# A change to a kernel

A Trainium2 kernel in raw Bass for eight cores. Each change is traced through the code before it is run; then its result is given, and at the end why.

## The inputs

From the reference program:

~~~python
kernel_name = 'mk_rec_standalone_d1_rec_r8_d2cd60'
_drawn_inputs = setup_inputs
def setup_inputs(seed: int=0):
    np.random.seed(seed)
    _w = jnp.asarray
    def _rec_inputs():
        import jax
        import jax.numpy as jnp
        _rk = jax.random.key(seed)
        r_inputs = -7.10856e-05 + 0.999911 * jax.random.normal(jax.random.fold_in(_rk, 1), (2048, 128, 128), jnp.float32)
        return r_inputs
    r_inputs = _rec_inputs()
    def _L0_rec_setup():
        import jax, jax.numpy as jnp
        import numpy as np
        BS, F, E = (512, 128, 128)
        A, NH = (128, 2)
        key = jax.random.key(seed)
        ks = jax.random.split(key, 12)
        s = 0.02
        return {'inputs': jax.random.normal(ks[0], (BS, F, E), dtype=jnp.float32), 'unary_w': jax.random.normal(ks[1], (NH, E), dtype=jnp.float32) * s, 'unary_b': jax.random.normal(ks[2], (NH,), dtype=jnp.float32) * s, 'wq_w': jax.random.normal(ks[3], (A, E), dtype=jnp.float32) * s, 'wq_b': jax.random.normal(ks[4], (A,), dtype=jnp.float32) * s, 'wk_w': jax.random.normal(ks[5], (A, E), dtype=jnp.float32) * s, 'wk_b': jax.random.normal(ks[6], (A,), dtype=jnp.float32) * s, 'wv_w': jax.random.normal(ks[7], (A, E), dtype=jnp.float32) * s, 'wv_b': jax.random.normal(ks[8], (A,), dtype=jnp.float32) * s, 'res_w': jax.random.normal(ks[9], (E, E), dtype=jnp.float32) * s, 'res_b': jax.random.normal(ks[10], (E,), dtype=jnp.float32) * s}
    _L0_rec_all = _L0_rec_setup()
    _L0_rec_in = {k: v for k, v in _L0_rec_all.items() if k in ('unary_w', 'unary_b', 'wq_w', 'wq_b', 'wk_w', 'wk_b', 'wv_w', 'wv_b', 'res_w', 'res_b')}
    del _L0_rec_all
    return {'r_inputs': r_inputs, 'L0_rec_unary_w': _L0_rec_in['unary_w'], 'L0_rec_unary_b': _L0_rec_in['unary_b'], 'L0_rec_wq_w': _L0_rec_in['wq_w'], 'L0_rec_wq_b': _L0_rec_in['wq_b'], 'L0_rec_wk_w': _L0_rec_in['wk_w'], 'L0_rec_wk_b': _L0_rec_in['wk_b'], 'L0_rec_wv_w': _L0_rec_in['wv_w'], 'L0_rec_wv_b': _L0_rec_in['wv_b'], 'L0_rec_res_w': _L0_rec_in['res_w'], 'L0_rec_res_b': _L0_rec_in['res_b']}
def setup_inputs(seed=0):
    import zlib
    import numpy as np
    out = dict(_drawn_inputs(seed))
    spreads = {}
    factors = {'L0_rec_unary_b': 200.0,
     'L0_rec_wq_w': 8.0,
     'L0_rec_wq_b': 8.0,
     'L0_rec_wk_w': 8.0,
     'L0_rec_wk_b': 8.0}
    for name, (base, spread) in spreads.items():
        noise = np.random.default_rng([zlib.crc32(name.encode()), seed]).standard_normal(out[name].shape)
        drawn = base * np.exp(spread * noise) if base else spread * noise
        out[name] = jnp.asarray(drawn.astype(out[name].dtype))
    for name, factor in factors.items():
        out[name] = (out[name] * factor).astype(out[name].dtype)
    return out
~~~

## The kernel

This version passes the check below.

~~~python
from contextlib import ExitStack
import concourse.bass as bass
from concourse import mybir
F32 = mybir.dt.float32
F32R = mybir.dt.float32r
ALU = mybir.AluOpType
ACT = mybir.ActivationFunctionType
AX = mybir.AxisListType
CORES = 8
GROUP = 4
SPAN = 8
QUERY, KEY = 0, 1
def attention_kernel(nc, x, w_qk, w_vru, b_qk, b_vru, out):
    GROUPS, E, _, F = x.shape
    A = w_qk.shape[2]
    VRU = w_vru.shape[1]
    VR = 2 * A
    NH = VRU - VR
    DPH = A // NH
    FH = F // NH
    N = NH * FH
    SPAN_BS = SPAN * GROUP
    INV_SQRT = float(DPH) ** -0.5
    assert NH == 2 and F == E == A == N == 128 and GROUPS % SPAN == 0
    assert INV_SQRT == 0.125
    def exists(t):
        return 0 <= t < GROUPS
    def wait(eng, sem, value):
        if value > 0:
            eng.wait_ge(sem, value)
    with ExitStack() as ctx:
        def sb(name, shape, dtype=F32):
            return ctx.enter_context(nc.sbuf_tensor(name, shape, dtype))
        BANK = 512
        def bank(name, banks=1):
            return ctx.enter_context(nc.psum_tensor(name, [128, banks * BANK], F32))
        def sem(name):
            return ctx.enter_context(nc.semaphore(name))
        X_RING, SPLIT_RING, VR_RING, QK_RING, V_RING, ATTN_RING, OUT_RING = 6, SPAN + 3, SPAN + 6, 3, 4, 4, 2
        ident = sb("ident", [128, 128])
        wqk = sb("wqk", [E, 2, A])
        wqk_hi = sb("wqk_hi", [E, 2, A], F32R)
        wqk_lo = sb("wqk_lo", [E, 2, A], F32R)
        wvru = sb("wvru", [E, VRU])
        wvru_hi = sb("wvru_hi", [E, VRU], F32R)
        wvru_lo = sb("wvru_lo", [E, VRU], F32R)
        w_mean = sb("w_mean", [E, 2, NH, DPH])
        bqk = sb("bqk", [A, NH, 2])
        b_centred = sb("b_centred", [A, 2])
        bvru = sb("bvru", [F, VRU])
        x_in = sb("x_in", [E, X_RING, GROUP, F])
        x_hi = sb("x_hi", [E, SPLIT_RING, GROUP, F], F32R)
        x_lo = sb("x_lo", [E, SPLIT_RING, GROUP, F], F32R)
        xsum = sb("xsum", [E, 2, NH, SPAN_BS])
        offset = sb("offset", [A, 2, NH, SPAN_BS])
        vr = sb("vr", [F, VR_RING, 2 * NH, GROUP, DPH])
        v = sb("v", [N, V_RING, NH, GROUP, DPH])
        qk = sb("qk", [128, QK_RING, 2, GROUP, NH + 1, FH])
        neg_max = sb("neg_max", [N, 2, NH, GROUP])
        row_sum = sb("row_sum", [N, 2, NH, GROUP])
        row_inv = sb("row_inv", [N, 2, NH, GROUP])
        attn = sb("attn", [N, ATTN_RING, NH, GROUP, N])
        attn_t = sb("attn_t", [N, 2, GROUP, NH, N])
        o_sb = sb("o_sb", [F, OUT_RING, GROUP, A])
        u_logit = sb("u_logit", [F, 2, SPAN_BS, NH])
        u_neg_max = sb("u_neg_max", [SPAN_BS, NH])
        u_exp = sb("u_exp", [SPAN_BS, NH, F])
        u_sum = sb("u_sum", [SPAN_BS, NH])
        u_inv = sb("u_inv", [SPAN_BS, NH])
        u_soft = sb("u_soft", [SPAN_BS, NH, NH, FH])
        unary = sb("unary", [N, 2, NH, SPAN_BS])
        vru_banks = bank("vru_banks", 2)
        qk_bank = bank("qk_bank")
        s_banks = bank("s_banks", NH)
        t_bank = bank("t_bank")
        o_bank = bank("o_bank")
        span_bank = bank("span_bank")
        x_loaded = [sem(f"x_loaded{r}") for r in range(X_RING)]
        qk_crossed = [sem(f"qk_crossed{r}") for r in range(QK_RING)]
        v_crossed = [sem(f"v_crossed{r}") for r in range(V_RING)]
        out_stored = [sem(f"out_stored{r}") for r in range(OUT_RING)]
        wvru_loaded, bvru_loaded, qk_weights_loaded = sem("wvru_loaded"), sem("bvru_loaded"), sem("qk_weights_loaded")
        ident_zeroed, ident_ready = sem("ident_zeroed"), sem("ident_ready")
        constant_step = sem("constant_step")
        wvru_hi_ready, wvru_lo_ready, constants_ready = sem("wvru_hi_ready"), sem("wvru_lo_ready"), sem("constants_ready")
        hi_ready, lo_ready = sem("hi_ready"), sem("lo_ready")
        xsum_ready = sem("xsum_ready")
        mean_ready, offset_ready = sem("mean_ready"), sem("offset_ready")
        vru_ready, vru_copied = sem("vru_ready"), sem("vru_copied")
        qk_ready, qk_copied = sem("qk_ready"), sem("qk_copied")
        s_ready = sem("s_ready")
        max_ready, exp_done = sem("max_ready"), sem("exp_done")
        inv_ready = sem("inv_ready")
        attn_ready, attn_share_ready = sem("attn_ready"), sem("attn_share_ready")
        attn_t_ready, attn_t_copied = sem("attn_t_ready"), sem("attn_t_copied")
        o_ready, o_copied = sem("o_ready"), sem("o_copied")
        u_turned, u_max_ready = sem("u_turned"), sem("u_max_ready")
        u_exp_done = sem("u_exp_done")
        u_inv_ready, u_soft_ready = sem("u_inv_ready"), sem("u_soft_ready")
        unary_turned, unary_copied = sem("unary_turned"), sem("unary_copied")
        DMA = 16
        CONSTANTS = 4
        SHARED = 2
        FIRST = -SPAN - 1
        LAST = GROUPS + 4
        def span(t):
            return t // SPAN + 1
        def lanes(t):
            return slice(t % SPAN * GROUP, (t % SPAN + 1) * GROUP)
        def half(i):
            return slice(i * 64, (i + 1) * 64)
        def value_banks(u, pair):
            return s_banks if u < SPAN and pair == 1 else vru_banks
        def score_banks(c):
            return vru_banks if late(c) and c % 2 == 1 else s_banks
        def shared(c):
            return c >= GROUPS - SHARED
        def late(c):
            return c + 2 >= GROUPS - SPAN
        block = ctx.enter_context(nc.Block())
        @block.sync
        def _(sp):
            def load(t):
                sp.dma_start(x_in[:, t % X_RING, :, :], x[t]).then_inc(x_loaded[t % X_RING], DMA)
            def token_values(t):
                sp.wait_ge(vru_copied, 2 * t + 2)
                wait(sp, o_ready, t - V_RING + 1)
                for g in range(NH):
                    for h in range(NH):
                        sp.dma_start(v[half(h), t % V_RING, g, :, :],
                                     vr[half(g), t % VR_RING, h, :, :]).then_inc(v_crossed[t % V_RING], DMA)
            sp.dma_start(wvru[:, :], w_vru).then_inc(wvru_loaded, DMA)
            load(0)
            sp.dma_start(bvru[:, :], b_vru.partition_broadcast(F)).then_inc(bvru_loaded, DMA)
            for t in range(1, 4):
                load(t)
            sp.dma_start(wqk[:, :, :], w_qk).then_inc(qk_weights_loaded, DMA)
            sp.dma_start(bqk[:, :, :], b_qk).then_inc(qk_weights_loaded, DMA)
            for t in range(4, X_RING):
                load(t)
            for s in range(FIRST, LAST + 1):
                e, ahead = s - 5, s + SPAN + X_RING
                if exists(e):
                    sp.wait_ge(o_copied, e + 1)
                    sp.dma_start(out[e], o_sb[:, e % OUT_RING, :, :]).then_inc(out_stored[e % OUT_RING], DMA)
                if exists(s):
                    sp.wait_ge(qk_copied, 2 * s + 2)
                    sp.dma_start(qk[half(0), s % QK_RING, :, :, 1, :],
                                 qk[half(1), s % QK_RING, :, :, 0, :]).then_inc(qk_crossed[s % QK_RING], DMA)
                    sp.dma_start(qk[half(1), s % QK_RING, :, :, 1, :],
                                 qk[half(0), s % QK_RING, :, :, 2, :]).then_inc(qk_crossed[s % QK_RING], DMA)
                if exists(s - 1):
                    token_values(s - 1)
                if ahead >= X_RING and exists(ahead):
                    sp.wait_ge(lo_ready, ahead - X_RING + 1)
                    sp.wait_ge(xsum_ready, ahead - X_RING + 1)
                    load(ahead)
            for r in range(OUT_RING):
                sp.wait_ge(out_stored[r], DMA * ((GROUPS - 1 - r) // OUT_RING + 1))
        @block.gpsimd
        def _(pool):
            nc.gpsimd.memset(ident[:, :], 0.0).then_inc(ident_zeroed, 1)
            pool.wait_ge(ident_zeroed, 1)
            nc.gpsimd.affine_select(out=ident[:, :], in_=ident[:, :], compare_op=ALU.not_equal, fill=1.0,
                                    base=0, pattern=[[-1, 128]], channel_multiplier=1).then_inc(ident_ready, 1)
            def low_part(a):
                pool.wait_ge(hi_ready, a + 1)
                nc.gpsimd.tensor_tensor(x_lo[:, a % SPLIT_RING, :, :], x_in[:, a % X_RING, :, :],
                                        x_hi[:, a % SPLIT_RING, :, :].bitcast(F32), ALU.subtract).then_inc(lo_ready, 1)
            def weights(c):
                if c % SPAN == 0:
                    pool.wait_ge(unary_copied, span(c))
                for g in range(NH - shared(c)):
                    pool.wait_ge(inv_ready, 2 * c + g + 1)
                    for b in range(GROUP):
                        at = c % SPAN * GROUP + b
                        last = nc.gpsimd.tensor_scalar(
                            attn[:, c % ATTN_RING, g, b, :], attn[:, c % ATTN_RING, g, b, :],
                            row_inv[:, c % 2, g, b:b + 1], unary[:, c // SPAN % 2, g, at:at + 1], ALU.mult, ALU.add)
                    last.then_inc(attn_ready, 1)
            for s in range(FIRST, LAST):
                if exists(s + SPAN + 1):
                    low_part(s + SPAN + 1)
                if exists(s - 2):
                    weights(s - 2)
        @block.scalar
        def _(act):
            def high_part(a):
                wait(act, qk_ready, 2 * (a - SPLIT_RING) + 2)
                act.wait_ge(x_loaded[a % X_RING], DMA * (a // X_RING + 1))
                nc.scalar.copy(x_hi[:, a % SPLIT_RING, :, :], x_in[:, a % X_RING, :, :]).then_inc(hi_ready, 1)
            def attn_t_copy(d, pair):
                act.wait_ge(attn_t_ready, 2 * d + pair + 1)
                nc.scalar.copy(attn_t[:, d % 2, 2 * pair:2 * pair + 2, :, :].rearrange("p b g n -> p (b g n)"),
                               t_bank[:, :]).then_inc(attn_t_copied, 1)
            def exponentials(c, g):
                act.wait_ge(max_ready, 2 * c + g + 1)
                for b in range(GROUP):
                    last = nc.scalar.activation(
                        attn[:, c % ATTN_RING, g, b, :], score_banks(c)[:, g * BANK + b * N:g * BANK + (b + 1) * N], ACT.Exp,
                        bias=neg_max[:, c % 2, g, b:b + 1], scale=1.0, accum_out=row_sum[:, c % 2, g, b:b + 1])
                last.then_inc(exp_done, 1)
            for s in range(FIRST, LAST):
                a, c, t = s + SPAN + 1, s - 2, s - 3
                if exists(t - 1):
                    attn_t_copy(t - 1, 1)
                if exists(a):
                    high_part(a)
                if exists(c):
                    exponentials(c, 0)
                if exists(t):
                    attn_t_copy(t, 0)
                if exists(c):
                    exponentials(c, 1)
                if s % SPAN == 0 and exists(s):
                    act.wait_ge(u_max_ready, span(s))
                    for h in range(NH):
                        nc.scalar.activation(u_exp[:, h, :], span_bank[0:SPAN_BS, h * F:(h + 1) * F], ACT.Exp,
                                             bias=u_neg_max[:, h:h + 1], scale=1.0,
                                             accum_out=u_sum[:, h:h + 1]).then_inc(u_exp_done, 1)
        @block.vector
        def _(dve):
            dve.wait_ge(wvru_loaded, DMA)
            nc.vector.tensor_copy(wvru_hi[:, :], wvru[:, :]).then_inc(wvru_hi_ready, 1)
            dve.wait_ge(wvru_hi_ready, 1)
            nc.vector.tensor_tensor(wvru_lo[:, :], wvru[:, :], wvru_hi[:, :].bitcast(F32), ALU.subtract).then_inc(wvru_lo_ready, 1)
            dve.wait_ge(bvru_loaded, DMA)
            def constants():
                dve.wait_ge(qk_weights_loaded, 2 * DMA)
                nc.vector.tensor_scalar(wqk[:, QUERY, :], wqk[:, QUERY, :], INV_SQRT, None, ALU.mult).then_inc(constant_step, 1)
                nc.vector.tensor_tensor(b_centred[:, :], bqk[:, 0, :], bqk[:, 1, :], ALU.subtract).then_inc(constant_step, 1)
                dve.wait_ge(constant_step, 2)
                nc.vector.tensor_copy(wqk_hi[:, :, :], wqk[:, :, :]).then_inc(constant_step, 1)
                for r in range(NH):
                    nc.vector.tensor_tensor(w_mean[:, :, r, :], wqk[:, :, 0:DPH], wqk[:, :, DPH:A], ALU.add).then_inc(constant_step, 1)
                nc.vector.tensor_scalar(b_centred[:, QUERY:KEY], b_centred[:, QUERY:KEY], INV_SQRT / NH, None,
                                        ALU.mult).then_inc(constants_ready, 1)
                nc.vector.tensor_scalar(b_centred[:, KEY:], b_centred[:, KEY:], 1.0 / NH, None, ALU.mult).then_inc(constants_ready, 1)
                dve.wait_ge(constant_step, 2 + 1 + NH)
                nc.vector.tensor_tensor(wqk_lo[:, :, :], wqk[:, :, :], wqk_hi[:, :, :].bitcast(F32), ALU.subtract).then_inc(constants_ready, 1)
                nc.vector.tensor_scalar(w_mean[:, :, :, :], w_mean[:, :, :, :], 1.0 / N, None, ALU.mult).then_inc(constants_ready, 1)
                dve.wait_ge(constants_ready, CONSTANTS)
            def centre(s, which):
                dve.wait_ge(qk_ready, 2 * s + which + 1)
                nc.vector.tensor_tensor(
                    qk[:, s % QK_RING, which, :, 0:NH + 1:2, :].rearrange("p b g f -> p g b f"),
                    qk_bank[:, :].rearrange("p (b g f) -> p g b f", b=GROUP, g=NH),
                    offset[:, which, :, lanes(s)].unsqueeze(3).broadcast_to([A, NH, GROUP, FH]),
                    ALU.add).then_inc(qk_copied, 1)
            def sums(u):
                dve.wait_ge(x_loaded[u % X_RING], DMA * (u // X_RING + 1))
                nc.vector.tensor_reduce(xsum[:, u // SPAN % 2, :, lanes(u)].rearrange("p g b -> p b g"),
                                        x_in[:, u % X_RING, :, :].rearrange("p b (g f) -> p b g f", g=NH),
                                        AX.X, ALU.add).then_inc(xsum_ready, 1)
            def values(u, pair):
                dve.wait_ge(vru_ready, 2 * u + pair + 1)
                by_bank = value_banks(u, pair)[:, :].rearrange("p (k n) -> p k n", k=2)
                batches = slice(2 * pair, 2 * pair + 2)
                nc.vector.tensor_tensor(
                    vr[:, u % VR_RING, :, batches, :].rearrange("p c b d -> p b c d"),
                    by_bank[:, :, 0:VR].rearrange("p k (c d) -> p k c d", d=DPH),
                    bvru[:, 0:VR].rearrange("p (c d) -> p c d", d=DPH).unsqueeze(1).broadcast_to([F, 2, 2 * NH, DPH]),
                    ALU.add)
                at = u % SPAN * GROUP + 2 * pair
                nc.vector.tensor_tensor(
                    u_logit[:, u // SPAN % 2, at:at + 2, :], by_bank[:, :, VR:VRU],
                    bvru[:, VR:VRU].unsqueeze(1).broadcast_to([F, 2, NH]), ALU.add).then_inc(vru_copied, 1)
            def maxima(c):
                dve.wait_ge(s_ready, c + 1)
                for g in range(NH):
                    nc.vector.tensor_reduce(neg_max[:, c % 2, g, :],
                                            score_banks(c)[:, g * BANK:(g + 1) * BANK].rearrange("p (b n) -> p b n", b=GROUP),
                                            AX.X, ALU.max, negate=True).then_inc(max_ready, 1)
            def inverse(c, g):
                dve.wait_ge(exp_done, 2 * c + g + 1)
                nc.vector.reciprocal(row_inv[:, c % 2, g, :], row_sum[:, c % 2, g, :]).then_inc(inv_ready, 1)
            def weights(c, g):
                dve.wait_ge(inv_ready, 2 * c + g + 1)
                for b in range(GROUP):
                    at = c % SPAN * GROUP + b
                    last = nc.vector.tensor_scalar(
                        attn[:, c % ATTN_RING, g, b, :], attn[:, c % ATTN_RING, g, b, :],
                        row_inv[:, c % 2, g, b:b + 1], unary[:, c // SPAN % 2, g, at:at + 1], ALU.mult, ALU.add)
                last.then_inc(attn_share_ready, 1)
            def output(d):
                dve.wait_ge(o_ready, d + 1)
                wait(dve, out_stored[d % OUT_RING], DMA * (d // OUT_RING))
                nc.vector.tensor_tensor(
                    o_sb[:, d % OUT_RING, :, :].rearrange("p b (h d) -> p b h d", h=NH),
                    o_bank[:, :].rearrange("p (b h d) -> p b h d", b=GROUP, h=NH),
                    vr[:, d % VR_RING, NH:2 * NH, :, :].rearrange("p h b d -> p b h d"),
                    ALU.add).then_inc(o_copied, 1)
            for s in range(FIRST, LAST):
                u, c, d = s + SPAN, s - 2, s - 4
                j = s % SPAN
                if exists(u):
                    sums(u)
                if j == 1 and exists(s - 1):
                    dve.wait_ge(u_exp_done, 2 * span(s))
                    nc.vector.reciprocal(u_inv[:, :], u_sum[:, :]).then_inc(u_inv_ready, 1)
                    dve.wait_ge(u_inv_ready, span(s))
                    nc.vector.tensor_tensor(
                        u_soft[:, :, :, :].rearrange("p g h f -> p h g f"),
                        u_exp[:, :, :].rearrange("p h (g f) -> p h g f", g=NH),
                        u_inv[:, :].unsqueeze(2).unsqueeze(3).broadcast_to([SPAN_BS, NH, NH, FH]), ALU.mult,
                    ).then_inc(u_soft_ready, 1)
                if exists(c):
                    maxima(c)
                if exists(u):
                    values(u, 0)
                if j == 0 and exists(s):
                    dve.wait_ge(u_turned, span(s))
                    nc.vector.tensor_reduce(
                        u_neg_max[:, :], span_bank[0:SPAN_BS, 0:NH * F].rearrange("p (h n) -> p h n", h=NH),
                        AX.X, ALU.max, negate=True).then_inc(u_max_ready, 1)
                if j == 1 and exists(s - 1):
                    dve.wait_ge(unary_turned, span(s))
                    nc.vector.tensor_copy(unary[:, s // SPAN % 2, :, :],
                                          span_bank[:, 0:NH * SPAN_BS].rearrange("p (g b) -> p g b", g=NH)
                                          ).then_inc(unary_copied, 1)
                if exists(s):
                    wait(dve, offset_ready, span(s))
                    centre(s, QUERY)
                if exists(c):
                    inverse(c, 0)
                if exists(d):
                    output(d)
                if exists(u):
                    values(u, 1)
                if exists(s):
                    centre(s, KEY)
                if exists(c):
                    inverse(c, 1)
                    if shared(c):
                        weights(c, 1)
                if s == FIRST + 2:
                    constants()
                if j == SPAN - 1 and exists(s + 1):
                    dve.wait_ge(mean_ready, span(s + 1))
                    wait(dve, qk_copied, 2 * s + 2)
                    nc.vector.tensor_tensor(
                        offset[:, :, :, :].rearrange("p w g b -> p w (g b)"),
                        b_centred[:, :].unsqueeze(2).broadcast_to([A, 2, NH * SPAN_BS]),
                        span_bank[:, 0:2 * NH * SPAN_BS].rearrange("p (w n) -> p w n", w=2),
                        ALU.subtract).then_inc(offset_ready, 1)
        @block.tensor
        def _(pe):
            pe.wait_ge(wvru_lo_ready, 1)
            def project(s, which):
                wait(pe, qk_copied, 2 * s + which)
                hi, lo = (part[:, s % SPLIT_RING, :, :].rearrange("p b f -> p (b f)") for part in (x_hi, x_lo))
                nc.tensor.matmul(qk_bank[:, :], wqk_lo[:, which, :], hi, start=True, stop=False)
                nc.tensor.matmul(qk_bank[:, :], wqk_hi[:, which, :], lo, start=False, stop=False)
                nc.tensor.matmul(qk_bank[:, :], wqk_hi[:, which, :], hi, start=False, stop=True).then_inc(qk_ready, 1)
            def values(u, pair):
                wait(pe, lo_ready, u + 1)
                wait(pe, vru_copied, 2 * u + pair - (u < SPAN))
                for k in range(2):
                    to = value_banks(u, pair)[:, k * BANK:k * BANK + VRU]
                    hi, lo = (part[:, u % SPLIT_RING, 2 * pair + k, :] for part in (x_hi, x_lo))
                    nc.tensor.matmul(to, lo, wvru_hi[:, :], start=True, stop=False)
                    nc.tensor.matmul(to, hi, wvru_lo[:, :], start=False, stop=False)
                    last = nc.tensor.matmul(to, hi, wvru_hi[:, :], start=False, stop=True)
                last.then_inc(vru_ready, 1)
            def scores(c):
                pe.wait_ge(qk_crossed[c % QK_RING], 2 * DMA * (c // QK_RING + 1))
                if late(c):
                    pe.wait_ge(vru_copied, 2 * GROUPS)
                wait(pe, exp_done, 2 * (c - late(c - 1)))
                for b in range(GROUP):
                    for g in range(NH):
                        q, k = (qk[half(g), c % QK_RING, which, b, g:g + 2, :].rearrange("p h f -> p (h f)") for which in (QUERY, KEY))
                        last = nc.tensor.matmul(score_banks(c)[:, g * BANK + b * N:g * BANK + (b + 1) * N], q, k,
                                                start=True, stop=True)
                last.then_inc(s_ready, 1)
            def turn_attn(d, pair):
                shares = max(0, d - (GROUPS - SHARED) + 1)
                pe.wait_ge(attn_ready, 2 * d + 2 - shares)
                wait(pe, attn_share_ready, shares)
                wait(pe, attn_t_copied, 2 * d + pair)
                for b in range(2):
                    for g in range(NH):
                        at = (b * NH + g) * N
                        last = nc.tensor.transpose(t_bank[:, at:at + N], attn[:, d % ATTN_RING, g, 2 * pair + b, :],
                                                   ident[:, :])
                last.then_inc(attn_t_ready, 1)
            def weighted(d):
                pe.wait_ge(v_crossed[d % V_RING], NH * NH * DMA * (d // V_RING + 1))
                wait(pe, o_copied, d)
                for b in range(GROUP):
                    if b % 2 == 0:
                        pe.wait_ge(attn_t_copied, 2 * d + b // 2 + 1)
                    for h in range(NH):
                        for g in range(NH):
                            last = nc.tensor.matmul(
                                o_bank[half(g), b * A + h * DPH:b * A + (h + 1) * DPH],
                                attn_t[:, d % 2, b, g, h * FH:(h + 1) * FH], v[:, d % V_RING, g, b, :],
                                start=True, stop=True)
                last.then_inc(o_ready, 1)
            for s in range(FIRST, LAST):
                u, c, t, d = s + SPAN, s - 2, s - 3, s - 4
                j = s % SPAN
                if exists(c):
                    scores(c)
                if exists(u):
                    values(u, 0)
                if j == 0 and exists(s):
                    pe.wait_ge(vru_copied, 2 * (s + SPAN))
                    pe.wait_ge(offset_ready, span(s))
                    for h in range(NH):
                        last = nc.tensor.transpose(span_bank[0:SPAN_BS, h * F:(h + 1) * F],
                                                   u_logit[:, s // SPAN % 2, :, h], ident[:, :])
                    last.then_inc(u_turned, 1)
                if j == 1 and exists(s - 1):
                    pe.wait_ge(u_soft_ready, span(s))
                    for g in range(NH):
                        last = nc.tensor.transpose(span_bank[:, g * SPAN_BS:(g + 1) * SPAN_BS],
                                                   u_soft[:, g, :, :].rearrange("p h f -> p (h f)"),
                                                   ident[0:SPAN_BS, 0:SPAN_BS])
                    last.then_inc(unary_turned, 1)
                if exists(s):
                    project(s, QUERY)
                if exists(t):
                    turn_attn(t, 0)
                if exists(d):
                    weighted(d)
                if exists(u):
                    values(u, 1)
                if exists(s):
                    project(s, KEY)
                if s == -1:
                    pe.wait_ge(ident_ready, 1)
                    pe.wait_ge(constants_ready, CONSTANTS)
                if j == SPAN - 1 and exists(u):
                    pe.wait_ge(xsum_ready, u + 1)
                    wait(pe, unary_copied, span(s) if s >= 0 else 0)
                    for which in (QUERY, KEY):
                        last = nc.tensor.matmul(
                            span_bank[:, which * NH * SPAN_BS:(which + 1) * NH * SPAN_BS],
                            w_mean[:, which, :, :].rearrange("p r d -> p (r d)"),
                            xsum[:, u // SPAN % 2, :, :].rearrange("p g b -> p (g b)"), start=True, stop=True)
                    last.then_inc(mean_ready, 1)
                if exists(t):
                    turn_attn(t, 1)
def kernel(r_inputs, L0_rec_unary_w, L0_rec_unary_b, L0_rec_wq_w, L0_rec_wq_b, L0_rec_wk_w, L0_rec_wk_b,
           L0_rec_wv_w, L0_rec_wv_b, L0_rec_res_w, L0_rec_res_b):
    import numpy as np
    import concourse.bacc as bacc
    from concourse.bass_utils import run_bass_kernel_spmd
    BS, F, E = r_inputs.shape
    A = L0_rec_wq_w.shape[0]
    groups = BS // CORES // GROUP
    x = np.asarray(r_inputs).reshape(CORES, groups, GROUP, F, E).transpose(0, 1, 4, 2, 3)
    b_own = np.stack([np.asarray(L0_rec_wq_b), np.asarray(L0_rec_wk_b)], axis=1)
    shared = {
        "w_qk": np.stack([np.asarray(L0_rec_wq_w).T, np.asarray(L0_rec_wk_w).T], axis=1),
        "w_vru": np.concatenate([np.asarray(w).T for w in (L0_rec_wv_w, L0_rec_res_w, L0_rec_unary_w)], axis=1),
        "b_qk": np.stack([b_own, np.concatenate([b_own[A // 2:], b_own[:A // 2]], axis=0)], axis=1),
        "b_vru": np.concatenate([np.asarray(b) for b in (L0_rec_wv_b, L0_rec_res_b, L0_rec_unary_b)], axis=0),
    }
    shared = {name: np.ascontiguousarray(a) for name, a in shared.items()}
    in_maps = [{"x": np.ascontiguousarray(x[core])} | shared for core in range(CORES)]
    nc = bacc.Bacc("TRN2", target_bir_lowering=False, num_devices=1)
    args = [nc.dram_tensor(name, a.shape, F32, kind="ExternalInput").ap() for name, a in in_maps[0].items()]
    args.append(nc.dram_tensor("out", (groups, F, GROUP, A), F32, kind="ExternalOutput").ap())
    attention_kernel(nc, *args)
    r = run_bass_kernel_spmd(nc, in_maps, core_ids=list(range(CORES)))
    out = np.stack([r.results[core]["out"] for core in range(CORES)])
    return np.ascontiguousarray(out.transpose(0, 1, 3, 2, 4)).reshape(BS, F, A)
~~~

## The check

Each version is built for the chip and then run in the instruction-level simulator with its race detector on. The run must end, and the outputs must be finite and agree with the reference within bounds. A version can fail by a data race, a semaphore race, a deadlock, NaN or inf, wrong values, a read of memory that it has not written, or a refusal by the build. The simulator fills memory that was never written with NaN and refuses most reads of bytes that still belong to an earlier tile.

## Change 1, to the kernel above

~~~diff
--- before.py
+++ after.py
@@ -102,7 +102,7 @@
         CONSTANTS = 4
         SHARED = 2
         FIRST = -SPAN - 1
-        LAST = GROUPS + 4
+        LAST = GROUPS + 5
         def span(t):
             return t // SPAN + 1
         def lanes(t):
@@ -139,7 +139,7 @@
             for t in range(4, X_RING):
                 load(t)
             for s in range(FIRST, LAST + 1):
-                e, ahead = s - 5, s + SPAN + X_RING
+                e, ahead = s - 6, s + SPAN + X_RING
                 if exists(e):
                     sp.wait_ge(o_copied, e + 1)
                     sp.dma_start(out[e], o_sb[:, e % OUT_RING, :, :]).then_inc(out_stored[e % OUT_RING], DMA)
@@ -149,8 +149,8 @@
                                  qk[half(1), s % QK_RING, :, :, 0, :]).then_inc(qk_crossed[s % QK_RING], DMA)
                     sp.dma_start(qk[half(1), s % QK_RING, :, :, 1, :],
                                  qk[half(0), s % QK_RING, :, :, 2, :]).then_inc(qk_crossed[s % QK_RING], DMA)
-                if exists(s - 1):
-                    token_values(s - 1)
+                if exists(s - 2):
+                    token_values(s - 2)
                 if ahead >= X_RING and exists(ahead):
                     sp.wait_ge(lo_ready, ahead - X_RING + 1)
                     sp.wait_ge(xsum_ready, ahead - X_RING + 1)
@@ -201,7 +201,7 @@
                         bias=neg_max[:, c % 2, g, b:b + 1], scale=1.0, accum_out=row_sum[:, c % 2, g, b:b + 1])
                 last.then_inc(exp_done, 1)
             for s in range(FIRST, LAST):
-                a, c, t = s + SPAN + 1, s - 2, s - 3
+                a, c, t = s + SPAN + 1, s - 2, s - 4
                 if exists(t - 1):
                     attn_t_copy(t - 1, 1)
                 if exists(a):
@@ -291,7 +291,7 @@
                     vr[:, d % VR_RING, NH:2 * NH, :, :].rearrange("p h b d -> p b h d"),
                     ALU.add).then_inc(o_copied, 1)
             for s in range(FIRST, LAST):
-                u, c, d = s + SPAN, s - 2, s - 4
+                u, c, d = s + SPAN, s - 2, s - 5
                 j = s % SPAN
                 if exists(u):
                     sums(u)
@@ -398,7 +398,7 @@
                                 start=True, stop=True)
                 last.then_inc(o_ready, 1)
             for s in range(FIRST, LAST):
-                u, c, t, d = s + SPAN, s - 2, s - 3, s - 4
+                u, c, t, d = s + SPAN, s - 2, s - 4, s - 5
                 j = s % SPAN
                 if exists(c):
                     scores(c)
~~~

### Trace

1. The hunks, in order.
 - `LAST = GROUPS + 5`: one more trip on ACT, DVE, PE, Pool and SP. With 2048/8/4 = 64 groups, LAST is 69.
 - SP `e = s - 6`: the store of `o_sb`, `o_copied`, `out_stored`.
 - SP `token_values(s - 2)`: DMA from `vr` to `v`, `v_crossed`.
 - ACT `t = s - 4`: `attn_t_copy`, `t_bank`, `attn_t`.
 - DVE `d = s - 5`: `output`, reading `o_bank` and `vr`.
 - PE `t = s - 4`, `d = s - 5`: `turn_attn` and `weighted`, reading `attn`, `attn_t`, `v`.
 Not moved: scores, maxima, exponentials, inverse and Pool's weights, all at `c = s - 2`.

2. Loop ends. Engine loops run s = -9..68 and SP runs to 69. The last `output` is d = 68-5 = 63, the last ACT copy is t-1 = 68-5 = 63, and the last `turn_attn` is t = 63 at s = 67. The last store is e = 69-6 = 63. `token_values(63)` is at s = 65. Nothing is dropped, and the final `out_stored` waits have all their increments.

3. Deadlock? At PE step s, `weighted(s-5)` waits `attn_t_copied` 2d+2, from ACT's `attn_t_copy(t-1,1)` at the head of ACT step s. That copy needs `turn_attn(s-5,1)`, the end of PE step s-1. `turn_attn(s-4,0)` waits `attn_t_copied` 2(s-4), the same copy. SP step s waits `o_copied` s-5, from DVE step s-1, then `qk_copied` 2s+2, then `o_ready` s-5 from PE step s-1. `weighted(s-5)` needs the `v` transfer issued at SP step s-3. Every wait points backwards, so no cycle appears.

4. `v`, ring of 4. `token_values(t)` waits `o_ready` t-3, so `weighted(t-4)` has finished. Per slot, the count 64*(d//4+1) cannot be met by the next token, because its DMAs are issued only after `weighted` of the previous one. Closed by `wait(sp, o_ready, t - V_RING + 1)`.

5. `vr`, ring of 14. At DVE step s, `values(s+8, ·)` overwrites the slot of token s-6. Its residual reader, `output(s-6)`, ran at DVE step s-1. That output waited `o_ready` s-5, whose `weighted(s-6)` waited `v_crossed` for the token, so the DMA reads are done too. With s = 20: `values(28)` overwrites slot 0, token 14, and `output(14)` was at step 19. PE's `values(28,0)` also waits `vru_copied` 56, raised after `output(14)` in DVE order. The margin is now one step, but it closes.

6. `attn`, ring of 4. `exponentials(c)` at s = c+2 overwrites token c-4. Its `max_ready` depends on `s_ready` c+1, and PE's `scores(c)` comes after `turn_attn(c-3,1)` of PE step s-1. Token c-4 is therefore turned already. `attn_t`, ring of 2: `turn_attn(d,0)` at step d+4 follows `weighted(d-2)` at step d+3, as the relative distance of t and d is unchanged. `o_sb` is protected by the `out_stored` wait.

7. `row_inv`, ring of 2, has an unmoved writer and reader, but its protection may have passed through a moved wait. The writer is DVE `inverse(c,g)`, `row_inv[:, c % 2, g, :]`. The reader is Pool `weights(c-2)`, `row_inv[:, c % 2, g, b:b + 1]`. `inverse` waits only `exp_done`. Does any chain hold `inverse(s-2,0)` until Pool finishes `weights(s-4)`? Before the change, PE step s-1 ran `turn_attn(s-4)`, which waits `attn_ready` 2(s-4)+2. PE's `scores(s-2)` at step s followed it, so `s_ready` carried the order to DVE. Now step s-1 turns only s-5, and `turn_attn(s-4,0)` comes at step s, after `scores` and after `project(s, QUERY)`.

8. Another chain in a middle trip, s = 20: `inverse(18,0)` against `weights(16)`. Pool step 18 runs `weights(16)`; Pool step 19 runs `low_part(28)`, giving `lo_ready` 29. PE `values(28,0)` at step 20 waits `lo_ready` 29, and DVE `values(28,0)` waits its `vru_ready` before `inverse(18,0)`. Each Pool core takes its instructions in order, and `lo_ready` needs all eight cores, so `weights(16)` has finished. This closes the early and middle trips, where u = s+8 exists.

9. The last trips. `low_part(a)` with a = s+9 ends at a = 63, Pool step 54, where it precedes `weights(52)`. At s = 55, u = 63 still exists and `lo_ready` 64 covers `weights(51)`, which `inverse(53,0)` needs. At s = 56, u = 64 does not exist. `inverse(54,0)` overwrites `row_inv[:, 0, 0, :]`, still read by Pool `weights(52)` with g = 0.

10. Waits before `inverse(54,0)` on DVE at s = 56:
 - `maxima(54)`: `s_ready` 55. PE has passed `turn_attn(51,1)`, whose `attn_ready` is 104 = tokens 0..51. Token 52 needs 106.
 - j = 0: `u_turned` 8, from PE before its `turn_attn(52,0)`; its waits are `vru_copied` and `offset_ready`.
 - `centre(56, QUERY)`: `qk_ready` 113, also before `turn_attn(52,0)`.
 - `exp_done` 109: ACT step 56 did `attn_t_copy(51,1)` and `exponentials(54,0)`; `attn_t_copy(52,0)` comes only afterwards.
 - SP's crossing of token 54 waits `o_copied` and `qk_copied`, nothing of Pool's token 52.
 - `output(50)` of step 55 waited on `weighted(50)`, which sits behind `turn_attn(51,0)`: token 51 again.
 None reaches `weights(52)`. Independent engines order themselves only through semaphores, as the Trainium skill's architecture overview says.

11. `inverse(54,1)` differs: it follows `output(51)`, whose `weighted(51)` sits after `turn_attn(52,0)` and its `attn_ready` 106. So g = 1 is ordered. For g = 0 the gap recurs at c = 54..63. `weights(62)` and `weights(63)` still run g = 0 on Pool, but no later `inverse` overwrites them.

12. Other two-slot buffers. `row_sum` is written by ACT after `max_ready` of c; DVE's `inverse(c-2)` precedes `maxima(c)`, so it closes. `neg_max` is rewritten by `maxima(c)`, after PE `scores(c)` waited on `exp_done` for at least token c-2. `unary` is rewritten for its parity 16 groups later, far behind turned tokens.

13. Forecast: counts, space and waits let the run end, but the late trips lose the only order between Pool's read of `row_inv` for token 52 and DVE's write for token 54. With the race detector on, a data race is expected first. Values may well be right on an actual schedule, since Pool normally has two steps to finish, but the order is absent on every schedule.

Verdict before the run: it fails with a data race (chance of passing: 8 in 100).

### Result

The version failed with a data race.

~~~text
RaceCondition: Single-core race (core 0)
WRITE(row_inv) without proper synchronization with prior op READ(row_inv) which is Pool instruction #488, but this WRITE is only synchronized with Pool instructions through #487.
Prior Instruction I-1601 :  PL TensorScalarPtr wait:S[inv_ready]>=105 out=[dt.float32@attn_set:[[4096, 128], [1, 128]]] in=[dt.float32@attn_set:[[4096, 128], [1, 128]], dt.float32@row_inv_set:[[16, 128], [1, 1]], dt.float32@unary_set+16:[[128, 128], [1, 1]]] op0=AluOpType.mult reverse0=False op1=AluOpType.add reverse1=False apply_transpose=False is_tensor_scalar_addr=False is_scalar_tensor_tensor=False is_tensor_tensor_scan=False negate_second_output=False 
Current Instruction I-4243 : DVE Reciprocal wait:S[exp_done]>=109 out=[dt.float32@row_inv_set:[[16, 128], [1, 4]]] in=[dt.float32@row_sum_set:[[16, 128], [1, 4]]]  update:S[inv_ready]++1
~~~

## Trying a fix

Step 10 found this fault: the WRITE is `inverse(54,0)` with `exp_done` 109, the READ is Pool's `weights(52)`, g = 0, with `inv_ready` 105. The repair makes `inverse(c,g)` wait for `attn_ready` 2*(c-2)+g+1, that is 2*c+g-3.

~~~diff
--- before.py
+++ after.py
@@ -273,4 +273,5 @@
                                             AX.X, ALU.max, negate=True).then_inc(max_ready, 1)
             def inverse(c, g):
+                wait(dve, attn_ready, 2 * c + g - 3)
                 dve.wait_ge(exp_done, 2 * c + g + 1)
                 nc.vector.reciprocal(row_inv[:, c % 2, g, :], row_sum[:, c % 2, g, :]).then_inc(inv_ready, 1)
~~~

For `inverse(54,0)` the wait is 105, raised by the last of the four Pool reads in question. The largest wait is 124 for c = 63, within the 124 that tokens 0..61 give before the shared ones. Pool needs only `inv_ready`, `unary_copied` and `hi_ready` of earlier steps, so no cycle should form. The other rings keep their order when recounted. The main risk is a second moved order that this race hid. Chance of passing: 93 in 100.

The patched version passed the check.

The run confirms that `wait(dve, attn_ready, 2 * c + g - 3)` closes the reported race and that no deadlock or second race followed; the patched version was not run on a chip. The patch cures the fault and leaves every line of the change in place. The overlap it takes from DVE, writing a `row_inv` slot before Pool's weights of two tokens earlier have read it, is the race itself. By step 11 the g = 0 wait alone would do, which no run tested.

## Why change 1 failed

The deciding rule comes from the code: no semaphore path joined Pool's read to DVE's write. `inverse` itself waited only on ACT. Before the change, PE step 55 ran `turn_attn(52, ...)` with `attn_ready` 106, and `scores(54)` at step 56 carried that order on to DVE.

The Trainium skill's architecture overview calls unsynchronised access to one memory a real hazard, so a chip is exposed too; whether its timing would corrupt values was not run.

The trace in hindsight. Steps 7 to 10 decided it, and step 9 found the exact pair, tokens 52 and 54 with g = 0.

One imprecise step. Step 13 says the late trips "lose the only order"; that holds for the wait, since in the earlier kernel all order from Pool's `weights(52)` passed through `turn_attn(52,0)`, but from there it reached `inverse(54,0)` by several routes, among them PE's `scores(54)`, `project(55, KEY)` and `values(63, 1)`, ACT's `attn_t_copy(52, 0)` ahead of `exponentials(54, 0)`, and `output(51)` on DVE at step 55 behind `weighted(51)`. With `turn_attn(52,0)` moved to step 56, none of these routes carries the order to `inverse(54,0)` any more.

The failing run confirms the pair of step 9; the recurrence through c = 63 in step 11 follows from the code but is not named in the message. The patched version waits for every token from 2 on, where the count is above 0, so it covers those tokens as well, and its pass showed no second fault.

To carry over. When a stage is moved to a later step, list the unmoved buffers whose reuse was ordered only through that stage's waits, and test the last trips separately, where a prefetch wait such as `lo_ready` no longer supplies the order.
